# A change to a kernel

A Trainium2 kernel in Tile for eight cores. Each change is traced through the code before it is run; then its result is given, and at the end why.

## The inputs

From the reference program:

~~~python
kernel_name = 'mk_adj_resnorm_d1_adj_512_66fe6e'
~~~

The reference program's inputs, by name, type and shape, before any split over the cores:

~~~text
x: bfloat16 [128, 128, 512]
adj: bfloat16 [128, 128, 128]
L0_gnn_W1: bfloat16 [1024, 512]
L0_gnn_b1: bfloat16 [1024]
L0_gnn_gamma: bfloat16 [1024]
L0_gnn_beta: bfloat16 [1024]
L0_gnn_W2: bfloat16 [512, 1024]
L0_gnn_b2: bfloat16 [512]
~~~

## The kernel

This version passes the check below.

~~~python
import numpy as np
from concourse import bass, mybir
from concourse.libnrt import PhysicalAddress, get_dma_mask_from_physical, logical_to_physical_core_id
N_CORES = 8
G = 16
C = 128
D = 512
HID = 1024
HT = HID // 128
DK = D // 128
GROUPS = [2] * 7 + [1, 1]
SENDS = [(2 * k, 2, 0, 512) for k in range(4)] + [(g, 1, 0, 512) for g in range(8, 15)] + [
    (15, 1, 0, 256), (15, 1, 256, 256)]
N_DRAM = 4
EPS = 1e-5
FLT_MIN = 1.1754943508222875e-38
def input_shard_spec():
    m = ("core_a", "core_b", "hbm")
    return {
        "x": (m, None, None),
        "adj": (m, None, None),
        "L0_gnn_W2": (m, None),
    }
def kernel(tc, ins, outs):
    nc = tc.nc
    bf = mybir.dt.bfloat16
    f32 = mybir.dt.float32
    AF = mybir.ActivationFunctionType
    OP = mybir.AluOpType
    AX = mybir.AxisListType
    ET = mybir.EngineType
    x, adj = ins["x"], ins["adj"]
    w1, w2 = ins["L0_gnn_W1"], ins["L0_gnn_W2"]
    b1, b2 = ins["L0_gnn_b1"], ins["L0_gnn_b2"]
    gamma, beta = ins["L0_gnn_gamma"], ins["L0_gnn_beta"]
    out = outs[0]
    recv_dram = [nc.dram_tensor(f"recv_d{k}", (7, SENDS[k][1], C, D), bf) for k in range(N_DRAM)]
    from contextlib import ExitStack
    with ExitStack() as es:
        P = lambda name, bufs=1: es.enter_context(tc.sbuf_pool(name=name, bufs=bufs))
        const = P("const")
        recvp = P("recvp")
        ap_ = P("ap", 2)
        axp = P("axp", 2)
        rtp = P("rtp", 2)
        r2p = P("r2p", 2)
        xpp = P("xpp", 2)
        tp = P("tp", 3)
        zp = P("zp", 3)
        resp = P("resp", 3)
        smp = P("smp", 3)
        PS = lambda name, bufs: es.enter_context(tc.psum_pool(name=name, bufs=bufs))
        ps_u = PS("ps_u", 2)
        ps_z = PS("ps_z", 2)
        ps_y = PS("ps_y", 1)
        ps_p = PS("ps_p", 2)
        ps_s = PS("ps_s", 1)
        recv = [None] * N_DRAM + [
            recvp.tile([128, 7, SENDS[k][1], SENDS[k][3]], bf, name=f"recv{k}") for k in range(N_DRAM, len(SENDS))
        ]
        xt = const.tile([128, G, D], bf, name="xt")
        adjt = const.tile([128, 4, 512], bf, name="adjt")
        wb = const.tile([128, 4, 128], bf, name="wb")
        w1n = const.tile([128, 8, 512], bf, name="w1n")
        w1T = const.tile([128, 8, 4, 128], bf, name="w1T")
        w2n = const.tile([64, HID], bf, name="w2n")
        vecs = const.tile([24, 128], bf, name="vecs")
        vcol = const.tile([128, 24], f32, name="vcol")
        vcolb = const.tile([128, 24], bf, name="vcolb")
        b2n = const.tile([128, D], bf, name="b2n")
        b2h = const.tile([128, D], bf, name="b2h")
        gall = const.tile([128, 8, 576], bf, name="gall")
        ident = const.tile([128, 128], bf, name="ident")
        ident2 = const.tile([128, 128], bf, name="ident2")
        ones = const.tile([128, 128], bf, name="ones")
        ind = const.tile([128, 4], bf, name="ind")
        epst = const.tile([128, 1], f32, name="epst")
        AT = const.tile([128, G, 128], bf, name="AT")
        def load_adj(q):
            nc.sync.dma_start(out=adjt[:, q, :], in_=adj[4 * q:4 * q + 4].rearrange("g (p i) e -> (g p) (i e)", i=4))
        def load_wb(q0, q1):
            src = adj[:, 0, :].rearrange("(q g) e -> g q e", g=4)[:, q0:q1, :].unsqueeze(1).to_broadcast(
                [4, 32, q1 - q0, 128])
            nc.sync.dma_start(out=wb[:, q0:q1, :], in_=src)
        def load_w1(c):
            nc.sync.dma_start(out=w1n[:, 2 * c:2 * c + 2, :],
                              in_=w1[256 * c:256 * c + 256, :].rearrange("(t p) d -> p t d", p=128))
        def load_x(eng, g0, n):
            eng.dma_start(out=xt[:, g0:g0 + n, :], in_=x[g0:g0 + n].rearrange("g c d -> c g d"))
        es2 = ExitStack()
        es2.enter_context(tc.manual_schedule())
        load_adj(0)
        load_wb(0, 1)
        load_w1(0)
        load_x(nc.sync, 0, 2)
        load_w1(1)
        nc.sync.dma_start(out=w2n[:], in_=w2[:, :])
        load_w1(2)
        load_w1(3)
        load_x(nc.sync, 2, 2)
        load_adj(1)
        load_wb(1, 2)
        nc.sync.dma_start(out=b2n[:], in_=b2[:].unsqueeze(0).to_broadcast([128, D]))
        for q in (2, 3):
            load_adj(q)
            load_wb(q, q + 1)
        nc.vector.memset(ones[:], 1.0)
        nc.gpsimd.affine_select(
            out=ident[:], in_=ones[:], compare_op=OP.is_equal, fill=0.0, base=0,
            pattern=[[-1, 128]], channel_multiplier=1)
        nc.vector.memset(epst[:], EPS)
        for i, v in enumerate((b1, gamma, beta)):
            nc.gpsimd.dma_start(out=vecs[8 * i:8 * i + 8, :], in_=v[:].rearrange("(t p) -> t p", p=128))
        nc.gpsimd.affine_select(
            out=ident2[:], in_=ones[:], compare_op=OP.is_equal, fill=0.0, base=0,
            pattern=[[-1, 128]], channel_multiplier=1)
        nc.gpsimd.tensor_scalar(out=ident2[:], in0=ident2[:], scalar1=2.0, scalar2=None, op0=OP.mult)
        nc.vector.memset(ind[:], 0.0)
        for g in range(4):
            nc.vector.memset(ind[32 * g:32 * g + 32, g:g + 1], 1.0)
        warm = smp.tile([128, 1], f32, name="warm")
        nc.scalar.activation(warm[:], epst[:], AF.Sqrt)
        groups = [list(range(8))]
        shared = [gall[:]] + [r[:] for r in recv if r is not None] + [r[:] for r in recv_dram]
        n_steps = len(GROUPS)
        starts = [sum(GROUPS[:k]) for k in range(n_steps)]
        with tc.collective(replica_groups=groups, shared_outs=shared, sems=1 + len(SENDS)) as cc:
            def a_pre(q):
                H = ap_.tile([128, 4, 128], bf, name="H")
                a = adjt[:, q, :].rearrange("k (i e) -> k i e", i=4)
                nc.vector.tensor_scalar(out=H[:], in0=a, scalar1=0.0, scalar2=None, op0=OP.not_equal)
                prod = ap_.tile([128, 4, 128], bf, name="prod")
                dsum = smp.tile([128, 4], f32, name="dsum")
                for i in range(4):
                    nc.vector.scalar_tensor_tensor(out=prod[:, i, :], in0=a[:, i, :], scalar=0.0, in1=wb[:, q, :],
                                                   op0=OP.not_equal, op1=OP.mult, accum_out=dsum[:, i:i + 1])
                dn = smp.tile([128, 4], f32, name="dn")
                nc.vector.tensor_scalar(out=dn[:], in0=dsum[:], scalar1=FLT_MIN, scalar2=None, op0=OP.max)
                nc.vector.reciprocal(dn[:], dn[:])
                nc.vector.scalar_tensor_tensor(out=dn[:], in0=dsum[:], scalar=0.0, in1=dn[:],
                                               op0=OP.is_gt, op1=OP.mult)
                Hd = ap_.tile([128, 4, 128], bf, name="Hd")
                for i in range(4):
                    nc.vector.tensor_scalar(out=Hd[:, i, :], in0=H[:, i, :], scalar1=dn[:, i:i + 1], scalar2=None,
                                            op0=OP.mult)
                return H, Hd
            def a_t1(H):
                pdeg = ps_s.tile([128, 4], f32, name="sp")
                for i in range(4):
                    nc.tensor.matmul(pdeg[:], lhsT=H[:, i, :], rhs=ind[:], start=(i == 0), stop=(i == 3))
                bi = smp.tile([128, 4], f32, name="bi")
                nc.vector.tensor_scalar(out=bi[:], in0=pdeg[:], scalar1=1.0, scalar2=None, op0=OP.max)
                nc.vector.reciprocal(bi[:], bi[:])
                pT = ps_p.tile([128, 2, 4, 128], bf, name="pp")
                for i in range(4):
                    nc.tensor.transpose(pT[:, 0, i, :], H[:, i, :], ident[:])
                htb = ap_.tile([128, 512], bf, name="htb")
                nc.scalar.copy(htb[:].rearrange("e (k i) -> e i k", i=4), pT[:, 0])
                return pT, htb, bi
            def a_t2(Hd, pT, bi, halves=1):
                for i in range(4):
                    nc.tensor.transpose(pT[:, 1, i, :], Hd[:, i, :], ident[:])
                hts = ap_.tile([128, 512], bf, name="hts")
                w = 4 // halves
                for h in range(halves):
                    gsl = slice(h * w, h * w + w)
                    nc.vector.tensor_tensor(
                        out=hts[:].rearrange("e (g p i) -> e i g p", g=4, i=4)[:, :, gsl],
                        in0=pT[:, 1].rearrange("e i (g p) -> e i g p", g=4)[:, :, gsl],
                        in1=bi[:, gsl].unsqueeze(1).unsqueeze(3).to_broadcast([128, 4, w, 32]), op=OP.mult)
                return hts
            def a_s(q, htb, hts, g0=0, g1=4):
                pS = ps_p.tile([128, g1 - g0, 128], f32, name="pp")
                for g in range(g0, g1):
                    cs = slice(128 * g, 128 * g + 128)
                    nc.tensor.matmul(pS[:, g - g0, :], lhsT=htb[:, cs], rhs=hts[:, cs], start=True, stop=True)
                nc.scalar.copy(AT[:, 4 * q + g0:4 * q + g1, :], pS[:])
            def w1_chunk(c, pool, name, engs):
                pw = pool.tile([128, 2, 4, 128], bf, name=name)
                for t in range(2):
                    for dk in range(DK):
                        nc.tensor.transpose(pw[:, t, dk, :], w1n[:, 2 * c + t, dk * 128:(dk + 1) * 128], ident[:])
                if engs == "a":
                    nc.scalar.copy(w1T[:, 2 * c:2 * c + 2], pw[:])
                else:
                    nc.vector.tensor_copy(w1T[:, 2 * c:2 * c + 2], pw[:])
            def ax_mm(g):
                px = ps_p.tile([128, DK, 128], f32, name="pp")
                for dk in range(DK):
                    nc.tensor.matmul(px[:, dk, :], lhsT=xt[:, g, dk * 128:(dk + 1) * 128],
                                     rhs=AT[:, g, :], start=True, stop=True)
                return px
            def build_ax(g0, n, engs):
                ax = axp.tile([128, DK, n, 128], bf, name="ax")
                for j in range(n):
                    px = ax_mm(g0 + j)
                    if engs[j] == "a":
                        nc.scalar.copy(ax[:, :, j, :], px[:])
                    else:
                        nc.vector.tensor_copy(ax[:, :, j, :], px[:])
                return ax
            H, Hd = a_pre(0)
            pT, htb, bi = a_t1(H)
            w1_chunk(0, ps_u, "pu", "a")
            hts = a_t2(Hd, pT, bi, 2)
            pv = ps_s.tile([128, 24], f32, name="sp")
            nc.tensor.matmul(pv[:], lhsT=vecs[:], rhs=ident[:24, :24], start=True, stop=True)
            nc.vector.tensor_copy(vcol[:], pv[:])
            nc.vector.tensor_copy(vcolb[:], pv[:])
            pg = ps_y.tile([128, 8, 64], bf, name="py")
            for t in range(HT):
                nc.tensor.transpose(pg[:, t, :], w2n[:, t * 128:(t + 1) * 128], ident[:64, :64])
            w2T = const.tile([128, 8, 64], bf, name="w2T")
            nc.vector.tensor_copy(w2T[:], pg[:])
            a_s(0, htb, hts, 0, 2)
            wg = const.tile([128, 8, 64], f32, name="wg")
            nc.gpsimd.tensor_tensor(out=wg[:], in0=w2T[:],
                                    in1=vcol[:, 8:16].unsqueeze(2).to_broadcast([128, 8, 64]), op=OP.mult)
            ax = build_ax(0, GROUPS[0], "va")
            w1_chunk(1, ps_u, "pu", "v")
            def w2_mid():
                pb = ps_s.tile([128, 2, 64], f32, name="sp")
                for m in range(2):
                    for t in range(HT):
                        nc.tensor.matmul(pb[:, m, :],
                                         lhsT=vcolb[:, 8 * (m + 1) + t:8 * (m + 1) + t + 1].to_broadcast([128, 128]),
                                         rhs=w2T[:, t, :], start=(t == 0), stop=(t == HT - 1))
                gs = const.tile([128, 576], bf, name="gs")
                mean = const.tile([128, 64], f32, name="mean")
                nc.vector.tensor_scalar(out=mean[:], in0=pb[:, 0, :], scalar1=1.0 / HID, scalar2=None, op0=OP.mult)
                nc.vector.tensor_tensor(out=gs[:, 0:512].rearrange("p (t o) -> p t o", t=8), in0=wg[:],
                                        in1=mean[:].unsqueeze(1).to_broadcast([128, 8, 64]), op=OP.subtract)
                nc.vector.tensor_copy(gs[:, 512:576], pb[:, 1, :])
                inc = cc.remote_dma_broadcast_einops(
                    gall[:], gs[:], remote_sem=cc.sems[0], repeat="R p f -> S p R f")
                for g in range(4, G, 4):
                    load_x(nc.gpsimd, g, 4)
                nc.gpsimd.tensor_scalar(out=b2h[:], in0=b2n[:], scalar1=0.5, scalar2=None, op0=OP.mult)
                return inc
            def layer1(k, n, ax, hooks, rT, alt=None, dve=()):
                for t in range(HT):
                    pool, nm = alt if alt and t % 2 else (ps_u, "pu")
                    pu = pool.tile([128, n * 128], f32, name=nm)
                    for dk in range(DK):
                        nc.tensor.matmul(pu[:], lhsT=w1T[:, t, dk, :],
                                         rhs=ax[:, dk].rearrange("p a b -> p (a b)"),
                                         start=(dk == 0), stop=(dk == DK - 1))
                    if t in dve:
                        nc.vector.tensor_scalar(out=rT[:, t, :], in0=pu[:], scalar1=vcol[:, t:t + 1], scalar2=0.0,
                                                op0=OP.add, op1=OP.max)
                    else:
                        nc.scalar.activation(rT[:, t, :], pu[:], AF.Relu, bias=vcol[:, t:t + 1], scale=1.0)
                    if t in hooks:
                        hooks[t]()
                return rT, r2
            def trees_pool(n, rT):
                sl = r2p.tile([128, 2, 2, n * 128], bf, name="sl")
                if n > 1:
                    s1 = r2p.tile([128, 4, n * 128], bf, name="s1")
                    nc.gpsimd.tensor_tensor(out=s1[:], in0=rT[:, 0:4, :], in1=rT[:, 4:8, :], op=OP.add)
                    nc.gpsimd.tensor_tensor(out=sl[:, 0], in0=s1[:, 0:2, :], in1=s1[:, 2:4, :], op=OP.add)
                return sl
            def squares(rT, r2, hs=(0, 1)):
                for h in hs:
                    nc.scalar.activation(r2[:, 4 * h:4 * h + 4, :], rT[:, 4 * h:4 * h + 4, :], AF.Square)
            def trees(n, r2, sl, eng=None):
                eng = eng or nc.vector
                l1 = r2p.tile([128, 4, n * 128], bf, name="l1")
                eng.tensor_tensor(out=l1[:], in0=r2[:, 0:4, :], in1=r2[:, 4:8, :], op=OP.add)
                eng.tensor_tensor(out=sl[:, 1], in0=l1[:, 0:2, :], in1=l1[:, 2:4, :], op=OP.add)
            class Stats:
                def __init__(self, k, apart=False):
                    self.n = n = GROUPS[k]
                    self.st = [None, ps_s.tile([128, n], f32, name="sp")] if apart else \
                        ps_s.tile([128, 2, n], f32, name="sp")
                    if apart:
                        self.st[0] = ps_y.tile([128, n], f32, name="py")
                    else:
                        self.st = [self.st[:, m, :] for m in range(2)]
                    self.rstd = smp.tile([128, n], f32, name="rstd")
                def mm(self, m, src, cnt):
                    for j in range(self.n):
                        for t in range(cnt):
                            nc.tensor.matmul(self.st[m][:, j:j + 1], lhsT=src[:, t, j * 128:(j + 1) * 128],
                                             rhs=ones[:, 0:1], start=(t == 0), stop=(t == cnt - 1))
                def sums(self):
                    ms = smp.tile([128, self.n], f32, name="ms")
                    nc.vector.tensor_scalar(out=ms[:], in0=self.st[0][:, :], scalar1=1.0 / 32, scalar2=None, op0=OP.mult)
                    self.msq = smp.tile([128, self.n], f32, name="msq")
                    nc.vector.tensor_tensor(out=self.msq[:], in0=ms[:], in1=ms[:], op=OP.mult)
                def squares(self):
                    self.var = smp.tile([128, self.n], f32, name="var")
                    for j in range(self.n):
                        nc.vector.tensor_scalar(out=self.var[:, j:j + 1], in0=self.st[1][:, j:j + 1],
                                                scalar1=self.msq[:, j:j + 1], scalar2=0.0,
                                                op0=OP.subtract, op1=OP.max)
                def root(self):
                    nc.scalar.activation(self.var[:], self.var[:], AF.Sqrt, bias=epst[:], scale=1.0 / HID)
                def recip(self):
                    nc.vector.reciprocal(self.rstd[:], self.var[:])
            def stats(k, sl):
                st = Stats(k)
                st.mm(0, sl[:, 0], 2)
                st.mm(1, sl[:, 1], 2)
                st.sums()
                st.squares()
                st.root()
                st.recip()
                return st.rstd
            def z_mm(pz, rT, j, hooks):
                cs = slice(j * 128, (j + 1) * 128)
                for t in range(HT):
                    nc.tensor.matmul(pz[:], lhsT=rT[:, t, cs], rhs=gall[:, :, t * 64:(t + 1) * 64],
                                     start=(t == 0), stop=(t == HT - 1))
                    if (j, t) in hooks:
                        hooks[(j, t)]()
            def z_out(p, pz, rstd, j):
                zs = zp.tile([128, 8, 64], bf, name="zs")
                nc.vector.scalar_tensor_tensor(
                    out=zs[:], in0=pz[:].rearrange("p (a b) -> p a b", b=64), scalar=rstd[:, j:j + 1],
                    in1=gall[:, :, 512:576], op0=OP.mult, op1=OP.add)
                p.zss.append(zs)
            def layer2a(k, rT, rstd, p, hooks):
                for j in range(GROUPS[k]):
                    pz = ps_z.tile([128, D], f32, name="pz")
                    z_mm(pz, rT, j, hooks)
                    z_out(p, pz, rstd, j)
            class LastGraph:
                h = 256
                def __init__(self, k, rT):
                    self.g, self.rT = starts[k], rT
                    self.pzs, self.pys = [], []
                def z(self, i, hooks):
                    self.pzs.append(ps_z.tile([128, self.h], f32, name="pz"))
                    for t in range(HT):
                        nc.tensor.matmul(self.pzs[i][:], lhsT=self.rT[:, t, :],
                                         rhs=gall[:, 4 * i:4 * i + 4, t * 64:(t + 1) * 64],
                                         start=(t == 0), stop=(t == HT - 1))
                        if t in hooks:
                            hooks[t]()
                def pre(self, i):
                    g, h = self.g, self.h
                    self.pys.append(ps_p.tile([128, h], f32, name="pp"))
                    cs = slice(i * h, i * h + h)
                    nc.tensor.matmul(self.pys[i][:], lhsT=AT[:, g, :], rhs=gall[:, 4 * i:4 * i + 4, 512:576],
                                     start=True, stop=False)
                    nc.tensor.matmul(self.pys[i][:], lhsT=ident2[:], rhs=xt[:, g, cs], start=False, stop=False)
                    nc.tensor.matmul(self.pys[i][:], lhsT=ones[0:1, :], rhs=b2n[0:1, cs], start=False, stop=False)
                def zs0(self, rstd):
                    self.zs = zp.tile([128, D], bf, name="zs")
                    nc.vector.tensor_scalar(out=self.zs[:, 0:self.h], in0=self.pzs[0][:], scalar1=rstd[:], scalar2=None,
                                            op0=OP.mult)
                def out(self, rstd):
                    h, pys, pzs, zs = self.h, self.pys, self.pzs, self.zs
                    nc.scalar.activation(zs[:, h:D], pzs[1][:], AF.Copy, scale=rstd[:])
                    bs = smp.tile([128, 2, 6], f32, name="bs2")
                    for i in range(2):
                        nc.tensor.matmul(pys[i][:], lhsT=AT[:, self.g, :], rhs=zs[:, i * h:i * h + h],
                                         start=False, stop=True)
                        nc.vector.bn_stats(out=bs[:, i, :], in_=pys[i][:])
                    mv = smp.tile([128, 2], f32, name="mvl")
                    nc.vector.bn_aggr(out=mv[:], in_=bs[:])
                    sd = smp.tile([128, 1], f32, name="sd")
                    nc.scalar.activation(sd[:], mv[:, 1:2], AF.Sqrt, bias=epst[:])
                    nc.vector.reciprocal(sd[:], sd[:])
                    nm = smp.tile([128, 1], f32, name="nm")
                    nc.vector.scalar_tensor_tensor(out=nm[:], in0=mv[:, 0:1], scalar=-1.0, in1=sd[:],
                                                   op0=OP.mult, op1=OP.mult)
                    res = [resp.tile([128, 1, h], bf, name=f"resh{i}", bufs=1) for i in range(2)]
                    nc.scalar.activation(res[1][:, 0, :], pys[1][:], AF.Identity, bias=nm[:], scale=sd[:])
                    nc.vector.tensor_scalar(out=res[0][:, 0, :], in0=pys[0][:], scalar1=mv[:, 0:1], scalar2=sd[:],
                                            op0=OP.subtract, op1=OP.mult)
                    send(len(SENDS) - 2, res[0][:])
                    send(len(SENDS) - 1, res[1][:])
            class L2b:
                def __init__(self, k):
                    self.k, self.g0, self.n = k, starts[k], GROUPS[k]
                    self.single = (self.g0 >= 10)
                    self.zss, self.xps, self.ts = [], [], []
                    self.mv = smp.tile([128, self.n, 2], f32, name="mv")
                    self.nm = None
                def y(self, j):
                    py = ps_y.tile([128, D], f32, name="py")
                    nc.tensor.matmul(py[:], lhsT=AT[:, self.g0 + j, :], rhs=self.zss[j][:].rearrange("p a b -> p (a b)"),
                                     start=True, stop=True)
                    tt = tp.tile([128, D], f32, name="tt")
                    nc.vector.scalar_tensor_tensor(out=tt[:], in0=self.xps[j][:], scalar=2.0, in1=py[:],
                                                   op0=OP.mult, op1=OP.add)
                    bs = smp.tile([128, 6], f32, name="bs")
                    nc.vector.bn_stats(out=bs[:], in_=tt[:])
                    nc.vector.bn_aggr(out=self.mv[:, j, :], in_=bs[:])
                    self.ts.append(tt)
                def xp(self):
                    for j in range(self.n):
                        xp = xpp.tile([128, D], f32, name=f"xp{j}")
                        nc.gpsimd.tensor_tensor(out=xp[:], in0=xt[:, self.g0 + j, :], in1=b2h[:], op=OP.add)
                        self.xps.append(xp)
                def xpa(self, j):
                    g = self.g0 + j
                    pa = ps_s.tile([128, 1], f32, name="sp")
                    nc.tensor.matmul(pa[:], lhsT=AT[:, g, :], rhs=ones[:, 0:1], start=True, stop=True)
                    ah = smp.tile([128, 1], f32, name="ah")
                    nc.vector.tensor_scalar(out=ah[:], in0=pa[:], scalar1=0.5, scalar2=None, op0=OP.mult)
                    ab = xpp.tile([128, 8, 64], f32, name="ab", bufs=2)
                    nc.scalar.activation(ab[:], gall[:, :, 512:576], AF.Copy, scale=ah[:])
                    xp = xpp.tile([128, D], f32, name=f"xpa{g}", bufs=1)
                    nc.gpsimd.tensor_tensor(out=xp[:], in0=xt[:, g, :], in1=ab[:].rearrange("p a b -> p (a b)"), op=OP.add)
                    nc.gpsimd.tensor_tensor(out=xp[:], in0=xp[:], in1=b2h[:], op=OP.add)
                    self.xps.append(xp)
                def z_act(self, pz, rstd, j):
                    zs = zp.tile([128, 8, 64], bf, name="zs")
                    nc.scalar.activation(zs[:].rearrange("p a b -> p (a b)"), pz[:], AF.Copy, scale=rstd[:, j:j + 1])
                    self.zss.append(zs)
                def root(self, j):
                    self.sd = smp.tile([128, 1], f32, name="sd")
                    nc.scalar.activation(self.sd[:], self.mv[:, j, 1:2], AF.Sqrt, bias=epst[:])
                def norm(self, j):
                    nc.vector.reciprocal(self.sd[:], self.sd[:])
                    self.nm = nm = smp.tile([128, 1], f32, name="nm")
                    nc.vector.scalar_tensor_tensor(out=nm[:], in0=self.mv[:, j, 0:1], scalar=-1.0, in1=self.sd[:],
                                                   op0=OP.mult, op1=OP.mult)
                def res(self, j, eng):
                    if self.nm is None and eng == "a":
                        self.norm(j)
                    elif self.nm is None:
                        nc.vector.reciprocal(self.sd[:], self.sd[:])
                    nm, self.nm = self.nm, None
                    res = resp.tile([128, 1, D], bf, name="res1", bufs=5)
                    if eng == "v":
                        nc.vector.tensor_scalar(out=res[:, 0, :], in0=self.ts[j][:], scalar1=self.mv[:, j, 0:1],
                                                scalar2=self.sd[:], op0=OP.subtract, op1=OP.mult)
                    else:
                        nc.scalar.activation(res[:, 0, :], self.ts[j][:], AF.Identity, bias=nm[:], scale=self.sd[:])
                    send(self.g0 + j - 4, res[:])
                def fin(self, j=None):
                    j0, n, idx = (j, 1, self.g0 + j - 5) if self.single else (0, self.n, self.k)
                    sd = smp.tile([128, n], f32, name="sd")
                    nc.scalar.activation(sd[:], self.mv[:, j0:j0 + n, 1], AF.Sqrt, bias=epst[:])
                    nc.vector.reciprocal(sd[:], sd[:])
                    nm = smp.tile([128, n], f32, name="nm")
                    nc.vector.scalar_tensor_tensor(out=nm[:], in0=self.mv[:, j0:j0 + n, 0], scalar=-1.0, in1=sd[:],
                                                   op0=OP.mult, op1=OP.mult)
                    res = resp.tile([128, n, D], bf, name="res")
                    for j in range(n):
                        nc.scalar.activation(res[:, j, :], self.ts[j0 + j][:], AF.Identity, bias=nm[:, j:j + 1],
                                             scale=sd[:, j:j + 1])
                    send(idx, res[:])
            def send(k, res):
                g0, n, c0, w = SENDS[k]
                sem = cc.sems[1 + k]
                by_rank = out[:, :, c0:c0 + w].rearrange("(r g) c d -> r g c d", g=G)[:, g0:g0 + n]
                for arm in tc.SwitchCoreId([ET.Pool, ET.SP], n=512):
                    rank = arm.logical % 8
                    base = arm.logical - rank
                    node = arm.node_id_4
                    p0 = logical_to_physical_core_id(base, node)
                    if rank != 0:
                        tgt = PhysicalAddress.from_phys(p0, node_id=node)
                        dst = recv[k][:, rank - 1] if recv[k] is not None else \
                            recv_dram[k][rank - 1].rearrange("n c d -> c n d")
                        cc.remote_dma(dst, res, remote_sem=sem, pid=tgt.pnc, routing_id=tgt.rid,
                                      dma_engine_mask=get_dma_mask_from_physical(arm.pa.phys, p0))
                    else:
                        total = sum(
                            bin(get_dma_mask_from_physical(logical_to_physical_core_id(base + r, node), p0)).count("1")
                            for r in range(1, 8))
                        src = recv[k][:] if recv[k] is not None else recv_dram[k][:]
                        cc.wait_inc(sem, total, acquire=[src])
                        if recv[k] is not None and n == 1:
                            nc.sync.dma_start(out=by_rank[1:8, 0].rearrange("r c d -> c r d"), in_=recv[k][:, :, 0, :])
                        else:
                            for r in range(1, 8):
                                if recv[k] is not None:
                                    nc.sync.dma_start(out=by_rank[r].rearrange("n c d -> c n d"), in_=recv[k][:, r - 1])
                                else:
                                    nc.sync.dma_start(out=by_rank[r], in_=recv_dram[k][r - 1])
                        nc.sync.dma_start(out=by_rank[0].rearrange("n c d -> c n d"), in_=res)
            state = {}
            inc = w2_mid()
            es2.close()
            tc.no_sync_barrier()
            prev, pend = None, None
            last = n_steps - 1
            def add(hk, key, fn):
                old = hk.get(key)
                hk[key] = (lambda: (old(), fn())) if old else fn
            def pre(q):
                state["H"] = a_pre(q)
            def tr(q):
                H, Hd = state["H"]
                pT, htb, bi = a_t1(H)
                state["hh"] = (htb, a_t2(Hd, pT, bi))
            for k in range(7):
                n = GROUPS[k]
                hk = {}
                nxt = L2b(k - 1) if k > 0 else None
                if k == 0:
                    add(hk, 0, lambda: w1_chunk(2, ps_z, "pz", "a"))
                    add(hk, 2, lambda: w1_chunk(3, ps_z, "pz", "v"))
                    add(hk, 4, lambda: a_s(0, htb, hts, 2, 4))
                else:
                    add(hk, 1, nxt.xp)
                if pend is not None:
                    if k < 6:
                        add(hk, 0, lambda p=pend: p.y(0))
                        add(hk, 2, lambda p=pend: p.y(1))
                        add(hk, 7, lambda p=pend: p.fin())
                    else:
                        add(hk, 0, lambda p=pend: (p.y(0), p.root(0), p.res(0, "a")))
                        add(hk, 2, lambda p=pend: (p.y(1), p.root(1), p.res(1, "a")))
                if k in (0, 2, 4):
                    add(hk, 5, lambda q=k // 2 + 1: pre(q))
                if k == 1:
                    add(hk, 1, lambda: tr(1))
                    add(hk, 6, lambda: a_s(1, *state["hh"]))
                if k in (3, 5):
                    add(hk, 3, lambda q=(k + 1) // 2: a_s(q, *state["hh"]))
                rT = rtp.tile([128, HT, n * 128], bf, name="rT")
                r2 = r2p.tile([128, HT, n * 128], bf, name="r2")
                layer1(k, n, ax, hk, rT)
                if k == 0:
                    cc.wait_inc(cc.sems[0], inc, acquire=[gall[:]])
                if prev is not None:
                    rstd = stats(k - 1, prev[1])
                ax = build_ax(starts[k + 1], GROUPS[k + 1], "vv")
                squares(rT, r2)
                sl = trees_pool(n, rT)
                hz = {}
                if k == 5:
                    p6, p7 = L2b(6), L2b(7)
                    p6.xpa(0)
                    p6.xpa(1)
                    p7.xpa(0)
                if k in (2, 4):
                    add(hz, (0, 3), lambda q=k // 2 + 1: tr(q))
                if prev is None:
                    trees(n, r2, sl)
                else:
                    if k < 6:
                        add(hz, (1, 2), lambda: trees(n, r2, sl))
                    layer2a(k - 1, prev[0], rstd, nxt, hz)
                    pend = nxt
                prev = (rT, sl, r2)
            tc.no_sync_barrier()
            with tc.manual_schedule():
                p5 = pend
                rT6, sl6, r26 = prev
                l16 = r2p.tile([128, 4, 256], bf, name="l1")
                nc.gpsimd.tensor_tensor(out=l16[:], in0=r26[:, 0:4, :], in1=r26[:, 4:8, :], op=OP.add)
                rT7 = rtp.tile([128, HT, 128], bf, name="rT")
                r27 = r2p.tile([128, HT, 128], bf, name="r2")
                hk = {}
                add(hk, 1, lambda: p5.y(0))
                add(hk, 4, lambda: p5.y(1))
                add(hk, 6, lambda: p5.root(0))
                layer1(7, 1, ax, hk, rT7, (ps_p, "pp"))
                p5.res(0, "a")
                p5.root(1)
                px8 = ax_mm(15)
                pz = ps_z.tile([128, D], f32, name="pz")
                st6 = Stats(6, True)
                def rest6():
                    st6.mm(1, l16, 4)
                    st6.squares()
                    st6.root()
                z_mm(pz, rT6, 0, {(0, 2): lambda: (st6.mm(0, sl6[:, 0], 2), st6.sums()), (0, 4): rest6})
                squares(rT7, r27, (0,))
                st6.recip()
                p6.z_act(pz, st6.rstd, 0)
                squares(rT7, r27, (1,))
                p5.res(1, "v")
                ax8 = axp.tile([128, DK, 1, 128], bf, name="ax")
                nc.vector.tensor_copy(ax8[:, :, 0, :], px8[:])
                pz = ps_z.tile([128, D], f32, name="pz")
                hz = {}
                add(hz, (1, 4), lambda: p6.y(0))
                def do7():
                    state["st7"] = st = Stats(7)
                    st.mm(0, rT7, HT)
                    st.mm(1, r27, HT)
                    st.sums()
                    st.squares()
                add(hz, (1, 6), do7)
                z_mm(pz, rT6, 1, hz)
                st7 = state["st7"]
                p6.z_act(pz, st6.rstd, 1)
                p6.root(0)
                st7.root()
                p6.res(0, "a")
                st7.recip()
                pz = ps_z.tile([128, D], f32, name="pz")
                z_mm(pz, rT7, 0, {(0, 3): lambda: p6.y(1)})
                p7.z_act(pz, st7.rstd, 0)
                p6.root(1)
                p6.res(1, "v")
                rT8 = rtp.tile([128, HT, 128], bf, name="rT")
                r28 = r2p.tile([128, HT, 128], bf, name="r2")
                hk = {}
                lg = LastGraph(8, rT8)
                add(hk, 1, lambda: lg.pre(0))
                add(hk, 3, lambda: p7.y(0))
                add(hk, 5, lambda: lg.pre(1))
                layer1(8, 1, ax8, hk, rT8, (ps_z, "pz"))
                for hs in (slice(0, 6), slice(6, 8)):
                    nc.vector.tensor_tensor(out=r28[:, hs, :], in0=rT8[:, hs, :], in1=rT8[:, hs, :], op=OP.mult)
                p7.root(0)
                st8 = Stats(8, True)
                def sums8():
                    st8.mm(0, rT8, HT)
                    st8.sums()
                    p7.norm(0)
                def rest8():
                    st8.mm(1, r28, HT)
                    st8.squares()
                    st8.root()
                    p7.res(0, "a")
                    st8.recip()
                lg.z(0, {2: sums8, 4: rest8})
                lg.zs0(st8.rstd)
                lg.z(1, {})
                lg.out(st8.rstd)
~~~

## The check

Each version is built for the chip and then run in the instruction-level simulator with its race detector on. The run must end, and the outputs must be finite and agree with the reference within bounds. A version can fail by a data race, a semaphore race, a deadlock, NaN or inf, wrong values, a read of memory that it has not written, or a refusal by the build. The simulator fills memory that was never written with NaN and refuses most reads of bytes that still belong to an earlier tile. Tile gives a tile its slot at its first write; tiles of one tag take their slots in the order in which the code first writes them, while other ready work may be reordered; a deadlock over slots is found when the kernel is built. The race detector takes semaphore waits and drains, with what follows from them, as order. Queue order serves between TensorE's matmuls and transposes, except in the row-tile case below; on another engine it does not order a compute instruction's write after an earlier compute instruction's read, whatever the distance. It also counts as data races, when nothing orders them, two engines on one PSUM bank and 32-partition quadrant, reads included; two matmuls from different row tiles of one tiling mode into one bank and quadrant; and two Pool instructions in which different Q7 cores both read or both write the same 16 partitions, the cores being counted from each operand's start partition. A wait on an engine's compute instruction covers its earlier compute instructions. Most reads of SBUF or PSUM bytes last written under another tensor's name are refused, padding included.

## Change 1, to the kernel above

~~~diff
--- before.py
+++ after.py
@@ -9,9 +9,9 @@
 HT = HID // 128
 DK = D // 128
 GROUPS = [2] * 7 + [1, 1]
-SENDS = [(2 * k, 2, 0, 512) for k in range(4)] + [(g, 1, 0, 512) for g in range(8, 15)] + [
+SENDS = [(2 * k, 2, 0, 512) for k in range(3)] + [(g, 1, 0, 512) for g in range(6, 15)] + [
     (15, 1, 0, 256), (15, 1, 256, 256)]
-N_DRAM = 4
+N_DRAM = 3
 EPS = 1e-5
 FLT_MIN = 1.1754943508222875e-38
 def input_shard_spec():
@@ -129,7 +129,7 @@
                 H = ap_.tile([128, 4, 128], bf, name="H")
                 a = adjt[:, q, :].rearrange("k (i e) -> k i e", i=4)
                 nc.vector.tensor_scalar(out=H[:], in0=a, scalar1=0.0, scalar2=None, op0=OP.not_equal)
-                prod = ap_.tile([128, 4, 128], bf, name="prod")
+                prod = ap_.tile([128, 4, 128], bf, name="prod", bufs=1)
                 dsum = smp.tile([128, 4], f32, name="dsum")
                 for i in range(4):
                     nc.vector.scalar_tensor_tensor(out=prod[:, i, :], in0=a[:, i, :], scalar=0.0, in1=wb[:, q, :],
@@ -375,7 +375,6 @@
             class L2b:
                 def __init__(self, k):
                     self.k, self.g0, self.n = k, starts[k], GROUPS[k]
-                    self.single = (self.g0 >= 10)
                     self.zss, self.xps, self.ts = [], [], []
                     self.mv = smp.tile([128, self.n, 2], f32, name="mv")
                     self.nm = None
@@ -425,26 +424,26 @@
                     elif self.nm is None:
                         nc.vector.reciprocal(self.sd[:], self.sd[:])
                     nm, self.nm = self.nm, None
-                    res = resp.tile([128, 1, D], bf, name="res1", bufs=5)
+                    res = resp.tile([128, 1, D], bf, name="res1", bufs=4)
                     if eng == "v":
                         nc.vector.tensor_scalar(out=res[:, 0, :], in0=self.ts[j][:], scalar1=self.mv[:, j, 0:1],
                                                 scalar2=self.sd[:], op0=OP.subtract, op1=OP.mult)
                     else:
                         nc.scalar.activation(res[:, 0, :], self.ts[j][:], AF.Identity, bias=nm[:], scale=self.sd[:])
-                    send(self.g0 + j - 4, res[:])
-                def fin(self, j=None):
-                    j0, n, idx = (j, 1, self.g0 + j - 5) if self.single else (0, self.n, self.k)
+                    send(self.g0 + j - 3, res[:])
+                def fin(self):
+                    n = self.n
                     sd = smp.tile([128, n], f32, name="sd")
-                    nc.scalar.activation(sd[:], self.mv[:, j0:j0 + n, 1], AF.Sqrt, bias=epst[:])
+                    nc.scalar.activation(sd[:], self.mv[:, :, 1], AF.Sqrt, bias=epst[:])
                     nc.vector.reciprocal(sd[:], sd[:])
                     nm = smp.tile([128, n], f32, name="nm")
-                    nc.vector.scalar_tensor_tensor(out=nm[:], in0=self.mv[:, j0:j0 + n, 0], scalar=-1.0, in1=sd[:],
+                    nc.vector.scalar_tensor_tensor(out=nm[:], in0=self.mv[:, :, 0], scalar=-1.0, in1=sd[:],
                                                    op0=OP.mult, op1=OP.mult)
-                    res = resp.tile([128, n, D], bf, name="res")
+                    res = resp.tile([128, n, D], bf, name="res", bufs=2)
                     for j in range(n):
-                        nc.scalar.activation(res[:, j, :], self.ts[j0 + j][:], AF.Identity, bias=nm[:, j:j + 1],
+                        nc.scalar.activation(res[:, j, :], self.ts[j][:], AF.Identity, bias=nm[:, j:j + 1],
                                              scale=sd[:, j:j + 1])
-                    send(idx, res[:])
+                    send(self.k, res[:])
             def send(k, res):
                 g0, n, c0, w = SENDS[k]
                 sem = cc.sems[1 + k]
@@ -501,7 +500,7 @@
                 else:
                     add(hk, 1, nxt.xp)
                 if pend is not None:
-                    if k < 6:
+                    if k < 5:
                         add(hk, 0, lambda p=pend: p.y(0))
                         add(hk, 2, lambda p=pend: p.y(1))
                         add(hk, 7, lambda p=pend: p.fin())
@@ -517,11 +516,12 @@
                     add(hk, 3, lambda q=(k + 1) // 2: a_s(q, *state["hh"]))
                 rT = rtp.tile([128, HT, n * 128], bf, name="rT")
                 r2 = r2p.tile([128, HT, n * 128], bf, name="r2")
+                if prev is not None:
+                    add(hk, 2, lambda k=k, sl=prev[1]: state.update(rstd=stats(k - 1, sl)))
                 layer1(k, n, ax, hk, rT)
                 if k == 0:
                     cc.wait_inc(cc.sems[0], inc, acquire=[gall[:]])
-                if prev is not None:
-                    rstd = stats(k - 1, prev[1])
+                rstd = state.get("rstd")
                 ax = build_ax(starts[k + 1], GROUPS[k + 1], "vv")
                 squares(rT, r2)
                 sl = trees_pool(n, rT)
~~~

### Trace

1. The hunks in order.
 - `SENDS` becomes 3 two-graph entries, 9 one-graph entries and 2 halves. `N_DRAM` is 3. This touches `recv`, `recv_dram`, `cc.sems` and the send indices.
 - `prod` gets `bufs=1` in pool `ap`.
 - `self.single` goes.
 - `res1` drops from 5 slots to 4, and its index becomes `self.g0 + j - 3`.
 - `fin` loses `j`, sends index `self.k`, and `res` drops from 3 slots to 2.
 - `if k < 5` replaces `if k < 6`.
 - `stats(k - 1, sl)` moves into hook 2 of `layer1`, and `rstd` travels through `state`.

2. Send indices. `len(SENDS)` = 3+9+2 = 14, so `sems=1 + len(SENDS)` gives 15, and the highest used is `cc.sems[14]`. In iteration k, `pend` is `L2b(k-2)`.
 - k=2,3,4 use `fin` on `L2b(0)`, `L2b(1)`, `L2b(2)`: indices 0,1,2 with g0 = 0,2,4 and n=2, which match.
 - k=5 uses `res` on `L2b(3)`, g0=6: indices 3 and 4, whose entries are g=6 and 7.
 - k=6 takes `L2b(4)`: indices 5 and 6, g=8 and 9.
 - The tail takes g=10..14 to 7..11, and `len(SENDS) - 2` and `- 1` are 12 and 13.
 Each index is sent once and each has its own semaphore. Shapes agree: `[128, 1, D]` against `recv[k][:, rank - 1]`, which is `[128, 1, 512]`. This closes at `send(self.g0 + j - 3, res[:])`.

3. `prod` with one slot. Its only access is `out=prod[:, i, :]` on VectorE; no line reads it. The second `a_pre` writes the slot after the first one's four writes, and Tile supplies the wait. No later write has to be waited for, so no slot cycle forms.

4. `res1` with four slots, in first-write order g=6,7,8,9,10,... Does the fifth write, g=10 in `p5.res(0, "a")`, wait on something later in the code? It waits for the send of g=6. On rank 0 that is the `nc.sync.dma_start` after `cc.wait_inc(sem, total, ...)`, which needs the other ranks' g=6. Those ranks send without waiting for rank 0 to receive earlier sends, because every `recv` tile is used once. All of this precedes g=10, so no cycle forms. `res` with two slots: `L2b(2)` waits for `L2b(0)`'s send, again earlier.

5. The moved statistics. Is `sl` complete when hook 2 of iteration k reads it? `sl[:, 0]` is written by `trees_pool` and `sl[:, 1]` by `trees`, both in iteration k-1. `trees` is called directly at k=0 and at hook (1, 2) for k=1..5. At k=6 the hook calls `stats(5, sl)`, whose `trees` ran at k=5. The lambda binds `k=k, sl=prev[1]`, so late binding does no harm. `rstd = state.get("rstd")` is None only at k=0, where `prev is None` bypasses `layer2a`.

6. The single `sp` slot. At k=1, hook 1 runs `tr(1)`, whose `pdeg` is read by `bi` before hook 2 writes the statistics tile. At k=2 and 4, `tr` comes in `hz`, after the statistics have been consumed. At k=5 the `xpa` tiles come after `layer1`. Each earlier user has its reader before the next first write, and Tile orders accesses to the bank. `py` in hook 2 comes before the statistics and lies in another pool.

7. `res` at k=5: `p.root(0)` creates `self.sd`, then `res(0, "a")` calls `norm`, which makes `nm`. `self.ts[j]` and `mv[:, j]` are written in `y(j)`. `xps` comes from `nxt.xp` at k=4. Names and order agree.

8. Space. Each new full `recv` tile is 7·512·2 = 7168 B. The pool goes from 7·7168+2·3584 = 57344 to 9·7168+7168 = 71680, a rise of 14336. The cuts are `prod` 1024, `res1` 1024 and `res` 2048, 4096 in all. The net growth is 10240 B per partition, so the total is needed.

9. `const`, padded to 32 B: `xt` 16384, `adjt` 4096, `wb` 1024, `w1n` 8192, `w1T` 8192, `w2n` 2048, `vecs` 256, `vcol` 96, `vcolb` 64, `b2n` and `b2h` 2048, `gall` 9216, `ident`, `ident2` and `ones` 768, `ind` and `epst` 64, `AT` 4096, `w2T` 1024, `wg` 2048, `gs` 1152, `mean` 256. Sum 61024.

10. The other pools.
 - `recvp` 71680, running 132704.
 - `ap`: four tags of 2·1024 and `prod` 1024 = 9216, running 141920.
 - `axp` 2·2048 = 4096, running 146016.
 - `rtp` 2·4096 = 8192, running 154208.
 - `r2p`: `r2` 8192, `sl`, `s1` and `l1` 4096 each = 20480, running 174688.
 - `xpp`: `xp0` and `xp1` 8192, `ab` 4096, `xpa12`, `xpa13` and `xpa14` 6144 = 18432, running 193120.
 - `tp` 6144, running 199264.
 - `zp` 3072, running 202336.
 - `resp`: `res` 4096, `res1` 4096, two `resh` 1024 = 9216, running 211552.
 - `smp`: 15 tags (`warm`, `dsum`, `dn`, `bi`, `rstd`, `ms`, `msq`, `var`, `bs2`, `mvl`, `sd`, `nm`, `mv`, `ah`, `bs`), 14 of 32 B and `bs2` of 64 B, three slots each: 1536, running 213088.

11. The limit. The Trainium skill's SBUF page gives 224 KiB active less 16 KiB of descriptor scratch, about 208 KiB, or 212992 B. The padded total 213088 is 96 B above it. The kernel before the change stood at 202848, with 10144 B free, and the change asks for 10240. Without padding the small tiles shrink by 68 B in `const` and 936 B in `smp`, giving 212084, which would fit by 908 B. The outcome therefore rests on padding; with tiles rounded to 32 B per partition, the last pool does not fit.

12. Is there an overlap that lowers the total? All pools are entered in one `ExitStack`, and `es2` closes only the manual schedule, so every pool lives to the end. No tag is shared between pools, so the sum stands.

13. Weighing. Indices, hooks, PSUM slots and send order close. The only fault found is space: 96 B over under 32-byte padding, met at build time before any run. The margin is so thin that a slightly larger usable size or a looser rounding would let the version through, and then nothing else found stands against it. The forecast is a build refusal for lack of SBUF, held with moderate confidence.

Verdict before the run: the build refuses it (chance of passing: 45 in 100).

### Result

The version was refused by the build.

~~~text
ValueError: Not enough space for pool "smp" with 1.5 kb per partition, max_allocated=0 in MemoryType.SB. There was 1.25 kb per partition left
Pool allocated at kernel.py:48
~~~

## Trying a fix

Steps 8 to 11 found this shortage. Pool "smp" asks 1.5 kb (1536 B) and 1.25 kb is left, about 256 B short rather than 96. A repair must free at least that; `prod`, which nothing reads, can shrink to one row of 128.

~~~diff
--- before.py
+++ after.py
@@ -130,8 +130,8 @@
                 a = adjt[:, q, :].rearrange("k (i e) -> k i e", i=4)
                 nc.vector.tensor_scalar(out=H[:], in0=a, scalar1=0.0, scalar2=None, op0=OP.not_equal)
-                prod = ap_.tile([128, 4, 128], bf, name="prod", bufs=1)
+                prod = ap_.tile([128, 128], bf, name="prod", bufs=1)
                 dsum = smp.tile([128, 4], f32, name="dsum")
                 for i in range(4):
-                    nc.vector.scalar_tensor_tensor(out=prod[:, i, :], in0=a[:, i, :], scalar=0.0, in1=wb[:, q, :],
+                    nc.vector.scalar_tensor_tensor(out=prod[:], in0=a[:, i, :], scalar=0.0, in1=wb[:, q, :],
                                                    op0=OP.not_equal, op1=OP.mult, accum_out=dsum[:, i:i + 1])
                 dn = smp.tile([128, 4], f32, name="dn")
~~~

`prod` falls from 1024 B to 256 B per partition, so 768 B come free against a shortage of about 256 B, and "smp" fits with roughly 512 B over. The four writes now share bytes, on VectorE alone and without a reader, as the memsets of `ind` already overlap. The sums still go to separate `dsum` columns. What remains is a fault that the build refusal hid, perhaps in the moved statistics or the earlier sends; the trace found none. Chance of passing: 85 in 100.

The patched version passed the check.

The patched version passes, so with 768 B freed every SBUF pool fits and the run shows no second fault; it was not run on a chip. The patch cures the fault for the check. It gives up the separate `prod` rows that the four VectorE writes of one `a_pre` call had, and no part of the change. A fourth `res1` slot given up would free 1024 B, but no run tried that.

## Why change 1 failed

The deciding rule is the message's: a pool must fit in what is left, and `smp` is the last SBUF pool entered. The pools before it sum to 211552 B, so what is left puts the usable space near 212832 B, 160 B under 208 KiB. The Trainium skill's SBUF page says about 208 KiB, and the code does not explain the difference. Before the change nothing but free room protected these lines: 9984 B by the same reckoning, against a net growth of 10240 B.

On a chip. The build refuses this version, so no program exists and nothing reaches a chip.

The trace in hindsight. The forecast was right, and by the real cause. Steps 8 to 10 decided it: the growth and the `smp` figure both hold on recount.

Step 11 is false in "96 B above it": 256 B are missing. Its "10144 B free" is likewise 9984 B, and its "would fit by 908 B" for unpadded tiles is 748 B. Step 13 repeats "96 B over". All four rest on reading about 208 KiB as exactly 212992 B.

The pool size in the message settles step 11's doubt over padding: without it `smp` would be 600 B. The refused build left steps 2 to 7 untested. The patched version keeps the change's indices, slot counts and hooks and passes, which agrees with their finding of no fault there.

To carry over. When a change adds SBUF tiles or slots, even if it trims others to pay for them, sum every pool with each tile's bytes per partition padded to a multiple of 32 B, and treat 208 KiB as approximate: here about 160 B less was usable.
